# A change to a kernel

A Trainium2 kernel in raw Bass. Each change is traced through the code before it is run; then its result is given, and at the end why.

## The inputs

The reference program's inputs, by name, type and shape:

~~~text
x: float32 [6250, 512]
src: int32 [100000]
dst: int32 [100000]
L0_gnn_t_emb: float32 [256]
L0_gnn_W: float32 [512, 512]
L0_gnn_b: float32 [512]
L0_gnn_Wt: float32 [256, 512]
L0_gnn_bt: float32 [512]
L1_gnn_Wl1: float32 [512, 512]
L1_gnn_Wr1: float32 [512, 512]
L1_gnn_b1: float32 [512]
L1_gnn_Wl2: float32 [512, 512]
L1_gnn_Wr2: float32 [512, 512]
L1_gnn_b2: float32 [512]
~~~

## The kernel

This version passes the check below. Parts that the changes do not touch are left out, as marked.

~~~python
import concourse.bass as bass
from concourse import mybir
from contextlib import ExitStack
def gnn_resnorm(nc, x, src, dst, t_emb, w0, b0, wt, bt, wl1t, wr1t, b1, wl2t, wr2t, b2, out):
    fp32, f32r, bf16 = mybir.dt.float32, mybir.dt.float32r, mybir.dt.bfloat16
    i32, u16 = mybir.dt.int32, mybir.dt.uint16
    ALU, ACT = mybir.AluOpType, mybir.ActivationFunctionType
    N, D = x.shape
    E = src.shape[0]
    P = 128
    T = -(-N // P)
    TAIL = N - (T - 1) * P
    KD = D // P
    KE = t_emb.shape[0] // P
    EPS = 1e-5
    TILE_BITS = 63
    assert T + 1 <= TILE_BITS
    CH = 2
    GROUP = CH * P
    SLOTS = 8
    HR = 4
    NG = -(-(-(-E // GROUP)) // SLOTS) * SLOTS
    REAL = -(-E // GROUP)
    NBLK = NG // SLOTS
    PLANES = 3
    NC = NG * CH
    QC = 7
    CQ = NC // QC
    NW = NG // HR
    SB = -(-NG // P)
    PR = 3
    SORT_GAP = 6500
    FIN_LAG = 3
    DEV_LAG = FIN_LAG + 1
    NORM_LAG = DEV_LAG + 1
    STORE_LAG = NORM_LAG + 1
    HALVES = 2
    assert STORE_LAG == FIN_LAG + 3
    ROOT_WINDOWS = 0.75 * NW
    ROOTS_DONE = 42
    assert ROOTS_DONE * SLOTS // HR > ROOT_WINDOWS + 2 * SLOTS // HR
    NL = 3
    EC = -(-E // P)
    HB = 34
    EPAD = NG * GROUP
    NB, BT = 7, T // 7
    assert EC % HB == 0 and NB * BT == T and EC // HB % 2 == 1
    assert CQ * QC == NC and CQ <= P and NG - REAL == 1 and NBLK % 2 == 1 and EPAD > P * EC
    ctx = ExitStack()
    with ctx:
        def sb(name, shape, dt, scope=ctx):
            return scope.enter_context(nc.sbuf_tensor(name, shape, dt))
        def pb(name, shape, dt):
            return ctx.enter_context(nc.psum_tensor(name, shape, dt))
        def sem(name):
            return ctx.enter_context(nc.semaphore(name))
        src_rows = nc.dram_tensor("src_rows", [NG, GROUP], i32, kind="Internal").ap()
        dst_rows = nc.dram_tensor("dst_rows", [NG, GROUP], i32, kind="Internal").ap()
        tables = [nc.dram_tensor(f"table{n}", [(T + (n == 0)) * P, PLANES * D], bf16, kind="Internal").ap() for n in range(NL)]
        rows32 = [nc.dram_tensor(f"rows32_{n}", [(T + 2) * P, D], fp32, kind="Internal").ap() for n in range(1, NL)]
        X = sb("X", [P, T, D], fp32)
        idx_tab = sb("idx_tab", [P, NC], fp32)
        dst_tab = sb("dst_tab", [P, NC + CH], fp32)
        tile_base = sb("tile_base", [P, T + 1], fp32)
        ended = sb("ended", [1, 1 + SB * P], i32)
        rooted = sb("rooted", [1, 1 + P], i32)
        brow = sb("brow", [P, D], f32r)
        b1_all = sb("b1_all", [P, D], fp32)
        ones = sb("ones", [P, P], fp32)
        ident = sb("ident", [P, P], fp32)
        iota_row = sb("iota_row", [P, P], bf16)
        zeros = sb("zeros", [P, P], bf16)
        ident_b = sb("ident_b", [P, P], bf16)
        dinv = sb("dinv", [P, T], fp32)
        rcnt = sb("rcnt", [P, T], fp32)
        sums = sb("sums", [P, T], fp32)
        root = sb("root", [P, T], fp32)
        sqsum = sb("sqsum", [P, T], fp32)
        eps = sb("eps", [P, 1], fp32)
        unsorted = sb("unsorted", [1, 8], i32)
        idx_ring = sb("idx_ring", [P, 2 * SLOTS * CH], i32)
        early = ExitStack()
        dst_nat = sb("dst_nat", [P, EC], i32, early)
        dst_hi_i = sb("dst_hi_i", [P, EC], i32, early)
        dst_lo_i = sb("dst_lo_i", [P, EC], i32, early)
        dst_hi = sb("dst_hi", [P, EC], bf16, early)
        dst_lo = sb("dst_lo", [P, EC], bf16, early)
        iota_lo = sb("iota_lo", [P, P, HB], bf16, early)
        oh_lo = sb("oh_lo", [P, 2, P, HB], bf16, early)
        oh_hi = sb("oh_hi", [P, 2, T, HB], bf16, early)
        dst_next = sb("dst_next", [P, EC], i32, early)
        next_hi_i = sb("next_hi_i", [P, EC], i32, early)
        next_hi = sb("next_hi", [P, EC], bf16, early)
        falls = sb("falls", [P, EC], bf16, early)
        fall_sum = sb("fall_sum", [P, 1], fp32, early)
        hpad = sb("hpad", [1, EPAD - E], i32, early)
        early.close()
        mid = ExitStack()
        stage = sb("stage", [P, 2, BT, PLANES, D], bf16, mid)
        left_of = sb("left_of", [P, 2, D], fp32, mid)
        cnt = sb("cnt", [P, T], fp32, mid)
        n_t = sb("n_t", [P, T], fp32, mid)
        end_t = sb("end_t", [P, T], fp32, mid)
        grp_f = sb("grp_f", [P, 2, T], fp32, mid)
        grp_i = sb("grp_i", [P, 2, T], i32, mid)
        grp_s = sb("grp_s", [P, 2, T], i32, mid)
        end_g = sb("end_g", [P, T], fp32, mid)
        iota_t = sb("iota_t", [P, T + 1], fp32, mid)
        iota_s = sb("iota_s", [P, SB], fp32, mid)
        pick = sb("pick", [P, SB + 1, T], fp32, mid)
        ended_s = sb("ended_s", [P, SB], fp32, mid)
        ended_w = sb("ended_w", [P, 1], fp32, mid)
        rooted_w = sb("rooted_w", [P, 2], fp32, mid)
        win_last = sb("win_last", [P, 1], fp32, mid)
        src_nat = sb("src_nat", [P, QC, P], i32, mid)
        drow_nat = sb("drow_nat", [P, QC, P], i32, mid)
        src_f = sb("src_f", [P, QC, P], fp32, mid)
        drow_f = sb("drow_f", [P, QC, P], fp32, mid)
        late_wt = sb("late_wt", [P, KE, D], fp32, mid)
        tcol = sb("tcol", [P, KE, 2], fp32, mid)
        bin_row = sb("bin_row", [P, D], fp32, mid)
        b1_row = sb("b1_row", [P, D], fp32, mid)
        b2_row = sb("b2_row", [P, D], fp32, mid)
        b2_hi = sb("b2_hi", [P, D], fp32, mid)
        mid.close()
        oh = sb("oh", [P, SLOTS, CH, P], bf16)
        oh_next = sb("oh_next", [P, CH, P], bf16)
        W = sb("W", [P, 2, KD, D], fp32)
        selfbuf = sb("selfbuf", [P, PLANES * D // 2], fp32)
        planes = sb("planes", [P, HALVES * PLANES * D], bf16)
        left = sb("left", [P, D], fp32)
        agg = sb("agg", [P, D], fp32)
# ... lines 133 to 136 left out
        sort_gap = sb("sort_gap", [P, SORT_GAP], fp32, sort)
        sort_src = sb("sort_src", [P, EC], i32, sort)
        sort_dst = sb("sort_dst", [P, EC], i32, sort)
        sort_tile_i = sb("sort_tile_i", [P, EC], i32, sort)
        sort_tile = sb("sort_tile", [P, EC], fp32, sort)
        sort_skip = sb("sort_skip", [P, EC], fp32, sort)
        before = sb("before", [P, P], fp32, sort)
# ... lines 144 to 150 left out
        raw = sb("raw", [P, SLOTS, CH, PLANES * D], bf16)
        sum_ps = pb("sum_ps", [P, 2 * D], fp32)
        aggT_ps = pb("aggT_ps", [P, D], fp32)
# ... lines 154 to 156 left out
        hist_ps = root_ps
# ... lines 158 to 167 left out
        S = {n: sem(n) for n in names}
# ... lines 169 to 172 left out
        def tile_of_x(t1):
            return X2[:, bass.ds(t1 * D - D, D)]
        def column(per_node, t1):
            return per_node[:, bass.ds(t1 - 1, 1)]
        def product(t1):
            return prod_ps[:, bass.ds((t1 % PR) * D, D)]
        def sums_of(L, t1, cols=D):
            return sum_ps[:, bass.ds(((t1 + T * L) % 2) * D, cols)]
        def plane(t1, p):
            return planes[:, bass.ds((t1 % HALVES) * (PLANES * D) + p * D, D)]
        def ended_before(which, g, groups):
            return nc.values_load_multi_w_load_instructions(
                ended[0:1, bass.ds(g, groups + 1)], engines=[which], min_val=0, max_val=T,
                skip_runtime_bounds_check_because="a count of the T tiles, made by a sum of T comparisons")[1]
        def rooted_before(which, b):
            return nc.values_load_multi_w_load_instructions(
                rooted[0:1, bass.ds(b * (SLOTS // HR), SLOTS // HR + 1)], engines=[which], min_val=0, max_val=T + 1,
                skip_runtime_bounds_check_because="held between 0 and T + 1 when it is made")[1]
        def lagged(t1, lag):
            return nc.s_assert_within(t1 - lag, 1, T, skip_runtime_bounds_check_because="the first tiles are left out")
        def each(eng, first, end, part, most=T):
            with eng.If(end > first):
                with eng.Fori(first & TILE_BITS, end) as t:
                    part(nc.s_assert_within(t + 1, 1, most, skip_runtime_bounds_check_because="a tile of the graph"))
                eng.nop()
        def load_columns(eng, buf, skip):
            for p0, p1 in ((0, P // 16 * 14), (P // 16 * 14, P - 1)):
                eng.dma_start(buf[p0:p1, :], dst[p0 * EC + skip:p1 * EC + skip].rearrange("(p c) -> p c", c=EC)
                              ).then_inc(S["dst_loaded"], 16)
            left = E - (P - 1) * EC - skip
            eng.dma_start(buf[P - 1:P, 0:left], dst[E - left:E].rearrange("(a c) -> a c", a=1)
                          ).then_inc(S["dst_loaded"], 16)
            eng.wait_ge(S["pad_made"], 1)
            eng.dma_start(buf[P - 1:P, left:EC], hpad[0:1, 0:EC - left]).then_inc(S["dst_loaded"], 16)
        @block.sync
        def _(sp):
# ... lines 209 to 254 left out
            def load_weights(n, w, done):
                sp.dma_start(W[:, n, :, :], w.rearrange("(k p) d -> p k d", p=P)).then_inc(S[done], 16)
# ... lines 257 to 265 left out
            for L in range(NL):
# ... lines 267 to 277 left out
                def landed(blk, n):
                    fills = NBLK if n < SLOTS - 1 else NBLK - 1
                    sp.wait_ge(slot_full[n], blk * (16 * CH) + 16 * CH * (fills * L + 1))
                    sp.sem_inc(S["gathered"], 1)
                with sp.Fori(0, ROOTS_DONE) as blk:
# ... lines 283 to 290 left out
                for n in range(SLOTS - 1):
                    landed(NBLK - 1, n)
                sp.wait_ge(S["pe_done"], NG * (L + 1))
                sp.sem_inc(S["gathered"], 1)
        @block.gpsimd
        def _(pool):
# ... lines 297 to 309 left out
            nc.gpsimd.iota(iota_row[:, :], [[1, P]], base=0, channel_multiplier=0,
                           allow_small_or_imprecise_dtypes=True).then_inc(S["consts_made"], 1)
            pool.wait_ge(S["consts_made"], 1)
            nc.gpsimd.affine_select(out=ident[:, :], in_=ident[:, :], compare_op=ALU.not_equal, fill=1.0, base=0,
# ... lines 314 to 317 left out
            nc.gpsimd.iota(iota_s[:, :], [[P, SB]], base=0, channel_multiplier=1,
                           allow_small_or_imprecise_dtypes=True).then_inc(S["consts_made"], 1)
            pool.wait_ge(S["order_known"], 1)
            with pool.If(pool.value_load(unsorted[0:1, 0:1], min_val=0, max_val=EPAD) > 0):
# ... lines 322 to 326 left out
                with pool.Fori(0, EC) as c:
                    pool.wait_ge(S["sort_placed"], c + 1)
                    for k, rows in enumerate((src_rows, dst_rows)):
                        pool.sem_inc(S["sort_taken"], 1)
                        nc.gpsimd.indirect_dma_start(
                            out=rows.rearrange("g (e a) -> (g e) a", a=1),
                            out_offset=bass.IndirectOffsetOnAxis(ap=place_i[:, 0:1], axis=0),
                            in_=edge_val[:, k:k + 1], in_offset=None,
                            bounds_check=last_edge, oob_is_err=False).then_inc(S["sort_scattered"], 16)
                pool.wait_ge(S["sort_done"], 2)
            pool.nop()
            pool.wait_ge(S["zero_stored"], 16 * 5)
            for L in range(NL):
# ... lines 340 to 342 left out
                else:
                    pool.wait_ge(S["planes_stored"], 16 * (T * L + STORE_LAG + HALVES))
                def gather(blk, half, groups):
                    pool.wait_ge(S["idx_copied"], blk + (NBLK * L + 1))
                    for n in range(groups):
                        pool.wait_ge(S["pe_done"], blk * SLOTS + (NG * L + n + 1))
                        pool.sem_inc(S["slot_claimed"], 1)
                        for j in range(CH):
                            at = (half * SLOTS + n) * CH + j
                            nc.gpsimd.indirect_dma_start(
                                out=raw[:, n, j, :], out_offset=None, in_=tables[L][:, :],
                                in_offset=bass.IndirectOffsetOnAxis(ap=idx_ring[:, at:at + 1], axis=0),
                            ).then_inc(slot_full[n], 16)
# ... lines 356 to 361 left out
        def _(dve):
            v = nc.vector
            count = [0]
            def link(ins):
                count[0] += 1
                ins.then_inc(S["chain"], 1)
                dve.wait_ge(S["chain"], count[0])
            def split_bias(row, high, low):
                link(v.tensor_copy(high[0:2, :].bitcast(f32r), row[0:2, :]))
                link(v.tensor_tensor(low[0:2, :], row[0:2, :], high[0:2, :], ALU.subtract))
                link(v.tensor_scalar(high[0:2, :], high[0:2, :], ident[0:2, 0:1], None, ALU.mult))
                v.scalar_tensor_tensor(brow[0:2, :], low[0:2, :], ident[0:2, 1:2], high[0:2, :], ALU.mult,
                                       ALU.add).then_inc(S["bias_made"], 1)
            dve.sem_inc(S["prod_read"], PR)
            dve.sem_inc(S["mean_ready"], DEV_LAG)
# ... lines 377 to 390 left out
            v.scalar_tensor_tensor(falls[:, :], next_hi[:, :], 0.0, falls[:, :], ALU.is_ge, ALU.mult,
                                   accum_out=fall_sum[:, :]).then_inc(S["order_read"], 1)
            dve.wait_ge(S["consts_made"], 1)
            dve.wait_ge(S["order_ps"], 1)
            v.tensor_copy(unsorted[0:1, 0:1], aggT_ps[0:1, 0:1]).then_inc(S["order_known"], 1)
            def one_hots(b, half):
                dve.wait_ge(S["oh_used"], b + 1)
                lo_b = dst_lo[:, bass.ds(b * HB, HB)].unsqueeze(1).to_broadcast([P, P, HB])
                hi_b = dst_hi[:, bass.ds(b * HB, HB)].unsqueeze(1).to_broadcast([P, T, HB])
                v.tensor_tensor(oh_lo[:, half, :, :], iota_lo[:, :, :], lo_b, ALU.is_equal)
                v.tensor_tensor(oh_hi[:, half, :, :], iota_lo[:, 0:T, :], hi_b,
                                ALU.is_equal).then_inc(S["oh_ready"], 1)
# ... lines 403 to 410 left out
            link(v.tensor_scalar(rcnt[:, :], cnt[:, :], 1.0, None, ALU.max))
            v.tensor_scalar(dinv[:, :], cnt[:, :], 1.0, None, ALU.add).then_inc(S["deg_made"], 1)
            link(v.reciprocal(rcnt[:, :], rcnt[:, :]))
            dve.wait_ge(S["deg_made"], 2)
# ... lines 415 to 420 left out
            dve.wait_ge(S["order_known"], 1)
            with dve.If(dve.value_load(unsorted[0:1, 0:1], min_val=0, max_val=EPAD) > 0):
                dve.wait_ge(S["sort_loaded"], 32)
                dve.wait_ge(S["sort_consts"], 1)
                v.tensor_scalar(sort_tile_i[:, :], sort_dst[:, :], 7, None,
                                ALU.arith_shift_right).then_inc(S["sort_made"], 1)
                dve.wait_ge(S["sort_made"], 1)
                v.tensor_copy(sort_tile[:, :], sort_tile_i[:, :]).then_inc(S["sort_made"], 1)
                dve.wait_ge(S["sort_made"], 2)
                v.tensor_scalar(sort_skip[:, :], sort_tile[:, :], 0.0, float(2 * EPAD), ALU.is_lt,
                                ALU.mult).then_inc(S["sort_done"], 1)
                dve.wait_ge(S["sort_done"], 1)
                with dve.Fori(0, EC) as c:
                    col = bass.ds(c, 1)
                    v.tensor_scalar(sort_oh[:, :], iota_t[:, 0:T], sort_tile[:, col], None,
                                    ALU.is_equal).then_inc(S["sort_oh_made"], 1)
                    v.tensor_copy(edge_val[:, 0:1], sort_src[:, col])
                    v.tensor_copy(edge_val[:, 1:2], sort_dst[:, col])
                    dve.wait_ge(S["sort_ranked"], c + 1)
                    v.tensor_tensor(sort_at[:, 0, :], aggT_ps[:, 0:T], grp_f[:, 0, :],
                                    ALU.add).then_inc(S["sort_read"], 1)
                    dve.wait_ge(S["sort_read"], c * 3 + 1)
                    v.scalar_tensor_tensor(sort_at[:, 1, :], sort_at[:, 0, :], 1.0, sort_oh[:, :], ALU.mult, ALU.mult,
                                           accum_out=place[:, :]).then_inc(S["sort_read"], 1)
                    dve.wait_ge(S["sort_read"], c * 3 + 2)
                    v.tensor_tensor(place_i[:, :], place[:, :], sort_skip[:, col],
                                    ALU.add).then_inc(S["sort_read"], 1)
                    dve.wait_ge(S["sort_read"], c * 3 + 3)
                    dve.sem_inc(S["sort_placed"], 1)
                    dve.wait_ge(S["sort_counted"], c + 1)
                    dve.wait_ge(S["sort_scattered"], (c + 1) * 32)
                dve.sem_inc(S["sort_done"], 1)
            dve.nop()
            link(v.tensor_copy(grp_i[:, 1, :], grp_f[:, 1, :]))
            link(v.tensor_scalar(grp_s[:, 1, :], grp_i[:, 1, :], 8, None, ALU.arith_shift_right))
            v.tensor_scalar(win_last[:, :], iota_s[:, 0:1], float(HR), float(HR - 1), ALU.mult, ALU.add)
            link(v.tensor_scalar(rooted_w[:, 1:2], iota_s[:, 0:1], -1.0 / ROOT_WINDOWS, 1.0 - 1.0 / ROOT_WINDOWS,
                                 ALU.mult, ALU.add))
            link(v.tensor_scalar(rooted_w[:, 1:2], rooted_w[:, 1:2], 0.0, None, ALU.max))
            link(v.tensor_tensor(rooted_w[:, 1:2], rooted_w[:, 1:2], rooted_w[:, 1:2], ALU.mult))
            link(v.tensor_scalar(rooted_w[:, 1:2], rooted_w[:, 1:2], float(-T), float(T + 1), ALU.mult, ALU.add))
            link(v.tensor_scalar(end_g[:, :], grp_s[:, 1, :], 0.0, float(REAL - 1), ALU.max, ALU.min))
            for q in range(SB):
                v.tensor_scalar(pick[:, q, :], end_g[:, :], iota_s[:, q:q + 1], 0.0, ALU.is_le,
                                ALU.add, accum_out=ended_s[:, q:q + 1])
            link(v.tensor_scalar(pick[:, SB, :], end_g[:, :], win_last[:, :], 0.0, ALU.is_le, ALU.add,
                                 accum_out=ended_w[:, :]))
            link(v.tensor_scalar(rooted_w[:, 0:1], ended_w[:, :], 1.0, rooted_w[:, 1:2], ALU.add, ALU.max))
            v.tensor_scalar(rooted_w[:, 0:1], rooted_w[:, 0:1], float(T + 1), None,
                            ALU.min).then_inc(S["ended_made"], 1)
            dve.wait_ge(S["rows_loaded"], 32)
            v.tensor_copy(drow_f[0:CQ, :, :], drow_nat[0:CQ, :, :])
            v.tensor_scalar(src_f[0:CQ, :, :], src_nat[0:CQ, :, :], 0.0, float(N - 1), ALU.max,
                            ALU.min).then_inc(S["rows_cast"], 1)
            def biases():
                dve.wait_ge(S["bias_ps"], 1)
                dve.wait_ge(S["consts_made"], 2)
                v.tensor_copy(ident_b[:, :], ident[:, :])
                v.tensor_copy(bin_row[0:1, :], selfT_ps[0:1, :]).then_inc(S["b0_made"], 1)
                split_bias(b2_row, b2_hi, b2_row)
                dve.wait_ge(S["b1_all_ps"], 1)
                v.tensor_copy(b1_all[:, :], sum_ps[:, D:2 * D])
                dve.wait_ge(S["ended_ps"], 1)
                v.tensor_copy(ended[0:1, 1:1 + SB * P], hist_ps[0:1, 0:SB * P])
                v.tensor_copy(rooted[0:1, 1:1 + P], aggT_ps[0:1, 0:P])
            def edge_tables():
                dve.wait_ge(S["src_ps"], 1)
                v.tensor_copy(idx_tab[:, 0:4 * CQ], tmp_ps[0][:, 0:4 * CQ])
                v.tensor_copy(idx_tab[:, 4 * CQ:NC], tmp_ps[1][:, 0:NC - 4 * CQ]).then_inc(S["tabs_made"], 1)
                dve.wait_ge(S["dst_ps"], 1)
                v.tensor_copy(dst_tab[:, 0:4 * CQ], tmp_ps[2][:, 0:4 * CQ])
                v.tensor_copy(dst_tab[:, 4 * CQ:NC], tmp_ps[3][:, 0:NC - 4 * CQ]).then_inc(S["tabs_made"], 1)
            def low_plane(t):
                dve.wait_ge(S["middle_made"], t + 1)
                b, k = t // BT, t % BT
                v.tensor_tensor(stage[:, b % 2, k, 2, :], left_of[:, t % 2, :], stage[:, b % 2, k, 1, :],
                                ALU.subtract).then_inc(S["staged"], 1)
            for t in range(T):
                dve.wait_ge(S["high_made"], t + 1)
                if t > 1:
                    dve.wait_ge(S["staged"], t - 1)
                v.scalar_tensor_tensor(left_of[:, t % 2, :], X[:, t, :], dinv[:, t:t + 1],
                                       stage[:, t // BT % 2, t % BT, 0, :], ALU.mult,
                                       ALU.subtract).then_inc(S["left_made"], 1)
                if t > 0:
# ... lines 506 to 515 left out
            def own_rows(L, r):
                with dve.If(r > 1):
                    prev = nc.s_assert_within(r - 1, 1, T, skip_runtime_bounds_check_because="round 1 is left out")
                    dve.wait_ge(S["root_ready"], r + (T + 1) * (L - 1))
                    if L == 1:
                        v.tensor_tensor(tile_of_x(prev), root_ps[:, :], b1_all[:, :],
                                        ALU.add).then_inc(S["root_added"], 1)
                    else:
                        v.tensor_tensor(tile_of_x(prev), root_ps[:, :], tile_of_x(prev),
                                        ALU.add).then_inc(S["root_added"], 1)
                dve.nop()
            def finish(L, t1):
# ... lines 528 to 532 left out
                if L == 1:
                    v.tensor_tensor(tile_of_x(t1), product(t1), tile_of_x(t1), ALU.add).then_inc(S["prod_read"], 1)
                    return
                v.scalar_tensor_tensor(tile_of_x(t1), product(t1), 1.0, tile_of_x(t1), ALU.mult, ALU.add,
                                       accum_out=column(sums, t1)).then_inc(S["prod_read"], 1)
                dve.wait_ge(S["prod_read"], t1 + (T * L + PR))
                v.tensor_scalar(column(sums, t1), column(sums, t1), -1.0 / D, None,
                                ALU.mult).then_inc(S["mean_ready"], 1)
            def norm(L, t1):
                ends = L // 2 * T
                dve.wait_ge(S["root_taken"], t1 + (ends + NORM_LAG))
                v.reciprocal(column(root, t1), column(root, t1)).then_inc(S["rstd_ready"], 1)
                dve.wait_ge(S["rstd_ready"], t1 + (ends + NORM_LAG))
                v.tensor_scalar(tile_of_x(t1), tile_of_x(t1), column(sums, t1), column(root, t1), ALU.add,
                                ALU.mult).then_inc(S["norm_ready"], 1)
            def split(L, t1):
                rows = tile_of_x(t1) if L == 0 else hbuf[:, :]
                tile = t1 + (T * L + STORE_LAG)
                dve.wait_ge(S["high_ready"], tile)
                if L == 1:
                    dve.wait_ge(S["h_ready"], t1 + (DEV_LAG + 1))
                dve.wait_ge(S["planes_ready"], tile)
                v.tensor_tensor(left[:, :], rows, plane(t1, 0), ALU.subtract).then_inc(S["split_step"], 1)
                dve.wait_ge(S["split_step"], tile * 2 - 1)
                v.tensor_copy(plane(t1, 1), left[:, :]).then_inc(S["split_step"], 1)
                dve.wait_ge(S["split_step"], tile * 2)
                v.tensor_tensor(plane(t1, 2), left[:, :], plane(t1, 1), ALU.subtract).then_inc(S["planes_ready"], 1)
            for L in range(NL):
                if L == 2:
                    dve.wait_ge(S["x_reloaded"], 16 * T)
                def one_hot(to, chunk, tile):
                    v_out = v.tensor_scalar(to, iota_row[:, :], tile_base[:, bass.ds(tile, 1)],
                                            dst_tab[:, bass.ds(chunk, 1)], ALU.add, ALU.is_equal)
                    return v_out
                def tile_end(g, t1):
                    dve.wait_ge(S["next_used"], t1 + T * L)
                    one_hot(oh_next[:, 0, :], g * CH, t1)
                    one_hot(oh_next[:, 1, :], g * CH + 1, t1).then_inc(S["next_made"], 1)
                    if L == 0:
                        v.tensor_tensor(tile_of_x(t1), selfT_ps[:, :], tile_of_x(t1),
                                        ALU.add).then_inc(S["x_biased"], 1)
                    with dve.If(t1 > FIN_LAG):
                        finish(L, lagged(t1, FIN_LAG))
                    dve.nop()
                    if L != 1:
                        with dve.If(t1 > NORM_LAG):
                            norm(L, lagged(t1, NORM_LAG))
                        dve.nop()
                    if L < 2:
                        lag = (STORE_LAG, DEV_LAG + 1)[L]
                        with dve.If(t1 > lag):
                            split(L, lagged(t1, lag))
                        dve.nop()
                def one_hots(g, n, tile):
                    dve.wait_ge(S["pe_done"], g + (NG * L + 1))
                    one_hot(oh[:, n, 0, :], g * CH, tile)
                    one_hot(oh[:, n, 1, :], g * CH + 1, tile).then_inc(S["oh_made"], 1)
                def groups(b):
                    ends = ended_before(mybir.EngineType.DVE, b * SLOTS, SLOTS)
                    if L > 0:
                        rounds = rooted_before(mybir.EngineType.DVE, b)
                    for n in range(SLOTS):
                        g = b * SLOTS + n
                        if L > 0 and n % HR == 0:
                            each(dve, rounds[n // HR], rounds[n // HR + 1], lambda r: own_rows(L, r), T + 1)
                        one_hots(g + 1, (n + 1) % SLOTS, ends[n + 1])
                        each(dve, ends[n], ends[n + 1], lambda t1: tile_end(g, t1))
# ... lines 600 to 629 left out
        def _(act):
# ... lines 631 to 643 left out
            def middle_plane(t):
                act.wait_ge(S["left_made"], t + 1)
                a.activation(stage[:, t // BT % 2, t % BT, 1, :], left_of[:, t % 2, :],
                             ACT.Copy).then_inc(S["middle_made"], 1)
# ... lines 648 to 657 left out
            def next_indices(to_half, of_block):
                a.activation(idx_ring[:, bass.ds(to_half * (SLOTS * CH), SLOTS * CH)],
                             idx_tab[:, bass.ds(of_block * (SLOTS * CH), SLOTS * CH)],
                             ACT.Copy).then_inc(S["idx_copied"], 1)
# ... lines 662 to 667 left out
            def take_transposed(L, t1):
                act.wait_ge(S["aggT_done"], t1 + T * L)
                a.activation(aggT[:, :], aggT_ps[:, :], ACT.Copy).then_inc(S["aggT_ready"], 1)
            def tile_end(L, t1):
                scale = (dinv, rcnt, rcnt)[L]
                with act.If(t1 > 1):
                    take_transposed(L, lagged(t1, 1))
                act.nop()
                act.wait_ge(S["sum_ready"], t1 + T * L)
                a.activation(agg[:, :], sums_of(L, t1), ACT.Copy,
                             scale=scale[:, bass.ds(t1 - 1, 1)]).then_inc(S["agg_ready"], 1)
                if L == 0:
                    act.dma_start(own_planes, tables[0][bass.ds(t1 * P, P), :]).then_inc(S["self_loaded"], 16)
                if L == 1:
                    with act.If(t1 > DEV_LAG + 1):
                        store_planes(L, lagged(t1, DEV_LAG + 1))
                    act.nop()
                    with act.If(t1 > DEV_LAG):
                        high_plane(L, lagged(t1, DEV_LAG))
                    act.nop()
                    return
                with act.If(t1 > DEV_LAG):
                    deviation(L, lagged(t1, DEV_LAG))
                act.nop()
                with act.If(t1 > STORE_LAG):
                    if L == 0:
                        store_planes(L, lagged(t1, STORE_LAG))
                    else:
                        store(lagged(t1, STORE_LAG))
                act.nop()
                if L == 0:
                    with act.If(t1 > NORM_LAG):
                        high_plane(L, lagged(t1, NORM_LAG))
                    act.nop()
            def own_rows(L, r):
                act.wait_ge(S["selfT_done"], r + (T + 2) * (L - 1))
                a.activation(selfT[:, :], selfT_ps[:, :], ACT.Copy).then_inc(S["selfT_ready"], 1)
                act.dma_start(selfbuf[:, 0:D], rows32[L - 1][bass.ds(r * P, P), :]).then_inc(S["self_loaded"], 16)
            def deviation(L, t1):
                act.wait_ge(S["mean_ready"], t1 + (L // 2 * T + DEV_LAG))
                a.activation(hbuf[:, :], tile_of_x(t1), ACT.Square, bias=column(sums, t1),
                             accum_out=column(sqsum, t1)).then_inc(S["squares_made"], 1)
                act.wait_ge(S["squares_made"], t1 + (L // 2 * T + DEV_LAG))
                a.activation(column(root, t1), column(sqsum, t1), ACT.Sqrt, scale=1.0 / D,
                             bias=eps[:, 0:1]).then_inc(S["root_taken"], 1)
            def high_plane(L, t1):
                tile = t1 + (T * L + STORE_LAG)
                if L == 0:
                    act.wait_ge(S["norm_ready"], t1 + STORE_LAG)
                    a.activation(plane(t1, 0), tile_of_x(t1), ACT.Copy).then_inc(S["high_ready"], 1)
                    act.dma_start(rows32[0][bass.ds(t1 * P - P, P), :], tile_of_x(t1)).then_inc(S["x_stored"], 16)
                    return
                act.wait_ge(S["prod_read"], t1 + (T * L + PR))
                act.wait_ge(S["h_stored"], (t1 + DEV_LAG) * 16)
                act.wait_ge(S["planes_ready"], tile)
                a.activation(hbuf[:, :], tile_of_x(t1), ACT.Relu).then_inc(S["h_ready"], 1)
                a.activation(plane(t1, 0), tile_of_x(t1), ACT.Relu).then_inc(S["high_ready"], 1)
                act.wait_ge(S["h_ready"], t1 + (DEV_LAG + 1))
                act.dma_start(rows32[1][bass.ds(t1 * P - P, P), :], hbuf[:, :]).then_inc(S["h_stored"], 16)
                act.wait_ge(S["high_ready"], tile)
                act.dma_start(tile_of_x(t1), rows32[0][bass.ds(t1 * P - P, P), :]).then_inc(S["x_reloaded"], 16)
            def store_planes(L, t1):
                act.wait_ge(S["planes_ready"], t1 + (T * L + STORE_LAG + 1))
                act.wait_ge(S["planes_stored"], t1 * 16 + (T * L + STORE_LAG + HALVES - 1) * 16)
                act.dma_start(tables[L + 1][bass.ds(t1 * P - P, P), :],
                              planes[:, bass.ds((t1 % HALVES) * (PLANES * D), PLANES * D)]
                              ).then_inc(S["planes_stored"], 16)
            def store(t1):
                act.wait_ge(S["norm_ready"], t1 + (T + STORE_LAG))
                full = nc.s_assert_within(t1, 1, T - 1, skip_runtime_bounds_check_because="not the last tile")
                act.dma_start(out[bass.ds(full * P - P, P), :], tile_of_x(full)).then_inc(S["out_stored"], 16)
            for L in range(NL):
                if L == 1:
# ... lines 741 to 749 left out
                def groups(b):
                    ends = ended_before(mybir.EngineType.Activation, b * SLOTS, SLOTS)
                    if L > 0:
                        rounds = rooted_before(mybir.EngineType.Activation, b)
                    for n in range(SLOTS):
                        if L > 0 and n % HR == 0:
                            each(act, rounds[n // HR], rounds[n // HR + 1], lambda r: own_rows(L, r), T + 1)
                        each(act, ends[n], ends[n + 1], lambda t1: tile_end(L, t1))
                    act.wait_ge(S["gathered"], b * SLOTS + (NG * L + SLOTS))
                    next_indices((b + L) % 2, (b + 2) % NBLK)
                with act.Fori(0, NBLK) as b:
# ... lines 761 to 791 left out
        def _(pe):
            mm = nc.tensor.matmul
            def clear(bank, cols):
                return mm(bank[:, 0:cols], zeros[:, :], zeros[:, 0:1].to_broadcast([P, cols]), start=True, stop=False,
                          skip_group_check=True)
# ... lines 797 to 799 left out
            pe.sem_inc(S["pe_done"], SLOTS)
            pe.sem_inc(S["next_used"], 1)
            pe.sem_inc(S["prod_ready"], FIN_LAG)
            pe.wait_ge(S["consts_made"], 2)
            pe.wait_ge(S["order_read"], 1)
            mm(aggT_ps[0:1, 0:1], fall_sum[:, :], ones[:, 0:1], start=True, stop=True).then_inc(S["order_ps"], 1)
            clear(hist_ps, T)
            def count(b, half):
                pe.wait_ge(S["oh_ready"], b + 1)
                for c in range(HB):
                    last = mm(hist_ps[:, 0:T], oh_lo[:, half, :, c], oh_hi[:, half, :, c], start=False, stop=False,
                              skip_group_check=True)
                last.then_inc(S["oh_used"], 1)
            with pe.Fori(0, EC // HB - 1, 2) as b:
                count(b, 0)
                count(b + 1, 1)
            count(EC // HB - 1, 0)
            mm(hist_ps[:, 0:T], zeros[:, :], zeros[:, 0:T], start=False, stop=True,
               skip_group_check=True).then_inc(S["hist_done"], 1)
            pe.wait_ge(S["deg_made"], 1)
            mm(tmp_ps[0][:, 0:T], ones[:, :], cnt[:, :], start=True, stop=True).then_inc(S["total_ps"], 1)
            pe.wait_ge(S["order_known"], 1)
            with pe.If(pe.value_load(unsorted[0:1, 0:1], min_val=0, max_val=EPAD) > 0):
                clear(aggT_ps, T)
                with pe.Fori(0, EC) as c:
                    pe.wait_ge(S["sort_oh_made"], c + 1)
                    mm(aggT_ps[:, 0:T], before[:, :], sort_oh[:, :], start=False, stop=True,
                       skip_group_check=True).then_inc(S["sort_ranked"], 1)
                    pe.wait_ge(S["sort_read"], c * 3 + 1)
                    mm(aggT_ps[:, 0:T], not_before[:, :], sort_oh[:, :], start=False, stop=True,
                       skip_group_check=True).then_inc(S["sort_counted"], 1)
            pe.nop()
            pe.wait_ge(S["loads_done"], 16 * (6 + 2 * KE))
            for k in range(KE):
                mm(selfT_ps[0:2, :], tcol[:, k, :], late_wt[:, k, :], start=(k == 0), stop=False)
            mm(selfT_ps[0:2, :], ones[0:2, 0:2], bin_row[0:2, :], start=False, stop=True).then_inc(S["bias_ps"], 1)
            mm(sum_ps[:, D:2 * D], ones[0:1, :], b1_row[0:1, :], start=True, stop=True).then_inc(S["b1_all_ps"], 1)
            pe.wait_ge(S["b0_made"], 1)
            mm(selfT_ps[:, :], ones[0:1, :], bin_row[0:1, :], start=True, stop=True).then_inc(S["b0_all_ps"], 1)
            pe.wait_ge(S["ended_made"], 1)
            for q in range(SB):
                nc.tensor.transpose(hist_ps[0:1, q * P:(q + 1) * P], ended_s[:, q:q + 1], ident[:, :])
            nc.tensor.transpose(aggT_ps[0:1, 0:P], rooted_w[:, 0:1], ident[:, :]).then_inc(S["ended_ps"], 1)
            pe.wait_ge(S["rows_cast"], 1)
            for rows, banks, done in ((src_f, tmp_ps[0:2], "src_ps"), (drow_f, tmp_ps[2:4], "dst_ps")):
                for q in range(QC):
                    last = nc.tensor.transpose(banks[q // 4][:, q % 4 * CQ:(q % 4 + 1) * CQ], rows[0:CQ, q, :],
                                               ident[0:CQ, 0:CQ])
                last.then_inc(S[done], 1)
            pe.wait_ge(S["tabs_made"], 2)
            def tile_end(L, n, t1):
                tile = t1 + T * L
                if L == 0:
                    pe.wait_ge(S["self_loaded"], t1 * 16)
                    for p in range(PLANES):
                        last = mm(sums_of(L, t1), ident_b[:, :], own_planes[:, p * D:(p + 1) * D], start=False,
                                  stop=(p == PLANES - 1), skip_group_check=True)
                    last.then_inc(S["sum_ready"], 1)
                else:
                    mm(sums_of(L, t1, 1), zeros[:, :], zeros[:, 0:1], start=False, stop=True,
                       skip_group_check=True).then_inc(S["sum_ready"], 1)
                pe.wait_ge(S["next_made"], tile)
                add_rows(sums_of(L, t1 + 1), oh_next, n, True).then_inc(S["next_used"], 1)
                with pe.If(t1 > 1):
                    weigh(L, lagged(t1, 1))
                pe.nop()
                pe.wait_ge(S["agg_ready"], tile)
                for k in range(KD):
                    last = nc.tensor.transpose(aggT_ps[:, k * P:(k + 1) * P], agg[:, k * P:(k + 1) * P], ident[:, :])
                last.then_inc(S["aggT_done"], 1)
            def weigh(L, t1):
                pe.wait_ge(S["wl_loaded"], 16 * (L + 1))
                pe.wait_ge(S["prod_read"], t1 + T * L)
                pe.wait_ge(S["aggT_ready"], t1 + T * L)
                by_weights(product(t1), aggT, 0, S["prod_ready"], True)
            def add_rows(bank, of, n, fresh):
                for j in range(CH):
                    for p in range(PLANES):
                        last = mm(bank, of[:, j, :], raw[:, n, j, p * D:(p + 1) * D], start=fresh, stop=False,
                                  skip_group_check=True)
                        fresh = False
                return last
            def by_weights(out_ps, xT, n, done, open_bank):
                for k in range(KD):
                    last = mm(out_ps, xT[:, k * P:(k + 1) * P], W[:, n, k, :], start=(open_bank and k == 0),
                              stop=(k == KD - 1))
                last.then_inc(done, 1)
            def own_rows(L, r):
                pe.wait_ge(S["root_added"], r + (T * (L - 1) + FIN_LAG))
                pe.wait_ge(S["selfT_ready"], r + (T + 1) * (L - 1))
                if L == 2:
                    mm(root_ps[:, :], ones[0:2, :].bitcast(f32r), brow[0:2, :], start=True, stop=False)
                by_weights(root_ps[:, :], selfT, 1, S["root_ready"], L == 1)
                pe.wait_ge(S["self_loaded"], (r + (T + 1 + (T + 2) * (L - 1) + 1)) * 16)
                transpose_own()
            def transpose_own():
                for k in range(KD):
                    last = nc.tensor.transpose(selfT_ps[:, k * P:(k + 1) * P], selfbuf[:, k * P:(k + 1) * P],
                                               ident[:, :])
                last.then_inc(S["selfT_done"], 1)
            clear(sums_of(0, 1), D)
            for L in range(NL):
                if L == 0:
                    pe.wait_ge(S["bias_made"], 1)
                else:
                    pe.wait_ge(S["wr_loaded"], 16 * L)
                    pe.wait_ge(S["self_loaded"], (T + 1 + (T + 2) * (L - 1) + 1) * 16)
                    transpose_own()
                def groups(b):
                    ends = ended_before(mybir.EngineType.PE, b * SLOTS, SLOTS)
                    if L > 0:
                        rounds = rooted_before(mybir.EngineType.PE, b)
                    for n in range(SLOTS):
                        g = b * SLOTS + n
                        if L > 0 and n % HR == 0:
                            each(pe, rounds[n // HR], rounds[n // HR + 1], lambda r: own_rows(L, r), T + 1)
                        pe.wait_ge(S["oh_made"], g + ((NG + 1) * L + 1))
                        pe.wait_ge(S["gathered"], g + (NG * L + 1))
                        with pe.If(ends[n + 1] > ends[n]):
                            add_rows(sums_of(L, ends[n] + 1), oh[:, n, :, :], n, False)
                            with pe.Fori(ends[n] & TILE_BITS, ends[n + 1]) as t:
                                tile_end(L, n, nc.s_assert_within(
                                    t + 1, 1, T, skip_runtime_bounds_check_because="a tile of the graph"))
                            mm(sums_of(L, ends[n + 1] + 1, 1), zeros[:, :], zeros[:, 0:1], start=False, stop=False,
                               skip_group_check=True).then_inc(S["pe_done"], 1)
                        with pe.Else():
                            add_rows(sums_of(L, ends[n] + 1), oh[:, n, :, :], n, False).then_inc(S["pe_done"], 1)
                        pe.nop()
                with pe.Fori(0, NBLK) as b:
                    groups(b)
                weigh(L, T)
_INS = ['x', 'src', 'dst', 'L0_gnn_t_emb', 'L0_gnn_W', 'L0_gnn_b', 'L0_gnn_Wt', 'L0_gnn_bt', 'L1_gnn_Wl1', 'L1_gnn_Wr1',
        'L1_gnn_b1', 'L1_gnn_Wl2', 'L1_gnn_Wr2', 'L1_gnn_b2']
_TRANSPOSED = ('L1_gnn_Wl1', 'L1_gnn_Wr1', 'L1_gnn_Wl2', 'L1_gnn_Wr2')
def build(nc, arrays):
    args = [nc.dram_tensor(f"in_{n}", arrays[f"in_{n}"].shape, mybir.dt.from_np(arrays[f"in_{n}"].dtype),
                           kind="ExternalInput").ap() for n in _INS]
    out = nc.dram_tensor("out_0", arrays["in_x"].shape, mybir.dt.float32, kind="ExternalOutput").ap()
    gnn_resnorm(nc, *args, out)
def kernel(**inputs):
    import numpy as np
    import concourse.bacc as bacc
    from concourse.bass_utils import run_bass_kernel_spmd
    nc = bacc.Bacc("TRN2", target_bir_lowering=False, num_devices=1)
    arrays = {}
    for n in _INS:
        w = np.asarray(inputs[n])
        arrays[f"in_{n}"] = np.ascontiguousarray(w.T if n in _TRANSPOSED else w)
    build(nc, arrays)
    return run_bass_kernel_spmd(nc, [arrays], core_ids=[0]).results[0]["out_0"]
~~~

## The check

Each version is built for the chip and then run in the instruction-level simulator with its race detector on. The run must end, and the outputs must be finite and agree with the reference within bounds. A version can fail by a data race, a semaphore race, a deadlock, NaN or inf, wrong values, a read of memory that it has not written, or a refusal by the build. The simulator fills memory that was never written with NaN and refuses most reads of bytes that still belong to an earlier tile. The race detector takes semaphore waits and drains, with what follows from them, as order. Queue order serves between TensorE's matmuls and transposes, except in the row-tile case below; on another engine it does not order a compute instruction's write after an earlier compute instruction's read, whatever the distance. It also counts as data races, when nothing orders them, two engines on one PSUM bank and 32-partition quadrant, reads included; two matmuls from different row tiles of one tiling mode into one bank and quadrant; and two Pool instructions in which different Q7 cores both read or both write the same 16 partitions, the cores being counted from each operand's start partition. A wait on an engine's compute instruction covers its earlier compute instructions. Most reads of SBUF or PSUM bytes last written under another tensor's name are refused, padding included.

## Change 1, to the kernel above

~~~diff
--- before.py
+++ after.py
@@ -29,6 +29,8 @@
     NW = NG // HR
     SB = -(-NG // P)
     PR = 3
+    WHOLE = (SB - 1) * P
+    assert WHOLE < NG and 2 * NG - WHOLE <= D and P + WHOLE <= D
     SORT_GAP = 6500
     FIN_LAG = 3
     DEV_LAG = FIN_LAG + 1
@@ -63,6 +65,7 @@
         dst_tab = sb("dst_tab", [P, NC + CH], fp32)
         tile_base = sb("tile_base", [P, T + 1], fp32)
         ended = sb("ended", [1, 1 + SB * P], i32)
+        halfway = sb("halfway", [1, NG], i32)
         rooted = sb("rooted", [1, 1 + P], i32)
         brow = sb("brow", [P, D], f32r)
         b1_all = sb("b1_all", [P, D], fp32)
@@ -105,9 +108,12 @@
         grp_i = sb("grp_i", [P, 2, T], i32, mid)
         grp_s = sb("grp_s", [P, 2, T], i32, mid)
         end_g = sb("end_g", [P, T], fp32, mid)
+        end_c = sb("end_c", [P, T], fp32, mid)
+        iota_c = sb("iota_c", [P, SB], fp32, mid)
+        halfway_s = sb("halfway_s", [P, SB], fp32, mid)
         iota_t = sb("iota_t", [P, T + 1], fp32, mid)
         iota_s = sb("iota_s", [P, SB], fp32, mid)
-        pick = sb("pick", [P, SB + 1, T], fp32, mid)
+        pick = sb("pick", [P, 2 * SB + 1, T], fp32, mid)
         ended_s = sb("ended_s", [P, SB], fp32, mid)
         ended_w = sb("ended_w", [P, 1], fp32, mid)
         rooted_w = sb("rooted_w", [P, 2], fp32, mid)
@@ -452,6 +458,8 @@
                 dve.sem_inc(S["sort_done"], 1)
             dve.nop()
             link(v.tensor_copy(grp_i[:, 1, :], grp_f[:, 1, :]))
+            v.tensor_scalar(grp_s[:, 0, :], grp_i[:, 1, :], 7, None, ALU.arith_shift_right)
+            v.tensor_scalar(iota_c[:, :], iota_s[:, :], float(CH), None, ALU.mult)
             link(v.tensor_scalar(grp_s[:, 1, :], grp_i[:, 1, :], 8, None, ALU.arith_shift_right))
             v.tensor_scalar(win_last[:, :], iota_s[:, 0:1], float(HR), float(HR - 1), ALU.mult, ALU.add)
             link(v.tensor_scalar(rooted_w[:, 1:2], iota_s[:, 0:1], -1.0 / ROOT_WINDOWS, 1.0 - 1.0 / ROOT_WINDOWS,
@@ -459,10 +467,13 @@
             link(v.tensor_scalar(rooted_w[:, 1:2], rooted_w[:, 1:2], 0.0, None, ALU.max))
             link(v.tensor_tensor(rooted_w[:, 1:2], rooted_w[:, 1:2], rooted_w[:, 1:2], ALU.mult))
             link(v.tensor_scalar(rooted_w[:, 1:2], rooted_w[:, 1:2], float(-T), float(T + 1), ALU.mult, ALU.add))
+            v.tensor_scalar(end_c[:, :], grp_s[:, 0, :], 0.0, float(CH * REAL - 1), ALU.max, ALU.min)
             link(v.tensor_scalar(end_g[:, :], grp_s[:, 1, :], 0.0, float(REAL - 1), ALU.max, ALU.min))
             for q in range(SB):
                 v.tensor_scalar(pick[:, q, :], end_g[:, :], iota_s[:, q:q + 1], 0.0, ALU.is_le,
                                 ALU.add, accum_out=ended_s[:, q:q + 1])
+                v.tensor_scalar(pick[:, SB + 1 + q, :], end_c[:, :], iota_c[:, q:q + 1], 0.0, ALU.is_le,
+                                ALU.add, accum_out=halfway_s[:, q:q + 1])
             link(v.tensor_scalar(pick[:, SB, :], end_g[:, :], win_last[:, :], 0.0, ALU.is_le, ALU.add,
                                  accum_out=ended_w[:, :]))
             link(v.tensor_scalar(rooted_w[:, 0:1], ended_w[:, :], 1.0, rooted_w[:, 1:2], ALU.add, ALU.max))
@@ -481,7 +492,9 @@
                 dve.wait_ge(S["b1_all_ps"], 1)
                 v.tensor_copy(b1_all[:, :], sum_ps[:, D:2 * D])
                 dve.wait_ge(S["ended_ps"], 1)
-                v.tensor_copy(ended[0:1, 1:1 + SB * P], hist_ps[0:1, 0:SB * P])
+                v.tensor_copy(ended[0:1, 1:1 + NG], hist_ps[0:1, 0:NG])
+                v.tensor_copy(halfway[0:1, 0:WHOLE], aggT_ps[0:1, P:P + WHOLE])
+                v.tensor_copy(halfway[0:1, WHOLE:NG], hist_ps[0:1, NG:2 * NG - WHOLE])
                 v.tensor_copy(rooted[0:1, 1:1 + P], aggT_ps[0:1, 0:P])
             def edge_tables():
                 dve.wait_ge(S["src_ps"], 1)
@@ -837,8 +850,11 @@
             pe.wait_ge(S["b0_made"], 1)
             mm(selfT_ps[:, :], ones[0:1, :], bin_row[0:1, :], start=True, stop=True).then_inc(S["b0_all_ps"], 1)
             pe.wait_ge(S["ended_made"], 1)
-            for q in range(SB):
+            for q in range(SB - 1):
                 nc.tensor.transpose(hist_ps[0:1, q * P:(q + 1) * P], ended_s[:, q:q + 1], ident[:, :])
+                nc.tensor.transpose(aggT_ps[0:1, (q + 1) * P:(q + 2) * P], halfway_s[:, q:q + 1], ident[:, :])
+            mm(hist_ps[0:1, WHOLE:NG], ended_s[:, SB - 1:SB], ident[:, 0:NG - WHOLE], start=True, stop=True)
+            mm(hist_ps[0:1, NG:2 * NG - WHOLE], halfway_s[:, SB - 1:SB], ident[:, 0:NG - WHOLE], start=True, stop=True)
             nc.tensor.transpose(aggT_ps[0:1, 0:P], rooted_w[:, 0:1], ident[:, :]).then_inc(S["ended_ps"], 1)
             pe.wait_ge(S["rows_cast"], 1)
             for rows, banks, done in ((src_f, tmp_ps[0:2], "src_ps"), (drow_f, tmp_ps[2:4], "dst_ps")):
@@ -847,7 +863,7 @@
                                                ident[0:CQ, 0:CQ])
                 last.then_inc(S[done], 1)
             pe.wait_ge(S["tabs_made"], 2)
-            def tile_end(L, n, t1):
+            def tile_end(L, n, t1, half):
                 tile = t1 + T * L
                 if L == 0:
                     pe.wait_ge(S["self_loaded"], t1 * 16)
@@ -859,7 +875,12 @@
                     mm(sums_of(L, t1, 1), zeros[:, :], zeros[:, 0:1], start=False, stop=True,
                        skip_group_check=True).then_inc(S["sum_ready"], 1)
                 pe.wait_ge(S["next_made"], tile)
-                add_rows(sums_of(L, t1 + 1), oh_next, n, True).then_inc(S["next_used"], 1)
+                with pe.If(half + 1 > t1):
+                    add_chunk(sums_of(L, t1 + 1), oh_next, n, 0, True)
+                    add_chunk(sums_of(L, t1 + 1), oh_next, n, 1, False).then_inc(S["next_used"], 1)
+                with pe.Else():
+                    add_chunk(sums_of(L, t1 + 1), oh_next, n, 1, True).then_inc(S["next_used"], 1)
+                pe.nop()
                 with pe.If(t1 > 1):
                     weigh(L, lagged(t1, 1))
                 pe.nop()
@@ -872,12 +893,10 @@
                 pe.wait_ge(S["prod_read"], t1 + T * L)
                 pe.wait_ge(S["aggT_ready"], t1 + T * L)
                 by_weights(product(t1), aggT, 0, S["prod_ready"], True)
-            def add_rows(bank, of, n, fresh):
-                for j in range(CH):
-                    for p in range(PLANES):
-                        last = mm(bank, of[:, j, :], raw[:, n, j, p * D:(p + 1) * D], start=fresh, stop=False,
-                                  skip_group_check=True)
-                        fresh = False
+            def add_chunk(bank, of, n, j, fresh):
+                for p in range(PLANES):
+                    last = mm(bank, of[:, j, :], raw[:, n, j, p * D:(p + 1) * D], start=(fresh and p == 0), stop=False,
+                              skip_group_check=True)
                 return last
             def by_weights(out_ps, xT, n, done, open_bank):
                 for k in range(KD):
@@ -916,14 +935,20 @@
                         pe.wait_ge(S["oh_made"], g + ((NG + 1) * L + 1))
                         pe.wait_ge(S["gathered"], g + (NG * L + 1))
                         with pe.If(ends[n + 1] > ends[n]):
-                            add_rows(sums_of(L, ends[n] + 1), oh[:, n, :, :], n, False)
+                            add_chunk(sums_of(L, ends[n] + 1), oh[:, n, :, :], n, 0, False)
+                            half = pe.value_load(halfway[0:1, bass.ds(g, 1)], min_val=0, max_val=T)
+                            with pe.If(ends[n] + 1 > half):
+                                add_chunk(sums_of(L, ends[n] + 1), oh[:, n, :, :], n, 1, False)
+                            pe.nop()
                             with pe.Fori(ends[n] & TILE_BITS, ends[n + 1]) as t:
                                 tile_end(L, n, nc.s_assert_within(
-                                    t + 1, 1, T, skip_runtime_bounds_check_because="a tile of the graph"))
+                                    t + 1, 1, T, skip_runtime_bounds_check_because="a tile of the graph"), half)
                             mm(sums_of(L, ends[n + 1] + 1, 1), zeros[:, :], zeros[:, 0:1], start=False, stop=False,
                                skip_group_check=True).then_inc(S["pe_done"], 1)
                         with pe.Else():
-                            add_rows(sums_of(L, ends[n] + 1), oh[:, n, :, :], n, False).then_inc(S["pe_done"], 1)
+                            for j in range(CH):
+                                last = add_chunk(sums_of(L, ends[n] + 1), oh[:, n, :, :], n, j, False)
+                            last.then_inc(S["pe_done"], 1)
                         pe.nop()
                 with pe.Fori(0, NBLK) as b:
                     groups(b)
~~~

### Trace

1. The diff in order.
- Constants: `WHOLE = (SB - 1) * P` and an assert.
- SBUF: `halfway` [1, NG] i32 permanent. In `mid`: `end_c`, `iota_c`, `halfway_s`, and `pick` from SB+1 to 2*SB+1 planes.
- DVE preparation: `grp_s[:, 0, :]`, `iota_c`, `end_c`, and SB more counts into `halfway_s`.
- DVE `biases`: `ended` copies NG columns instead of SB*P; two copies fill `halfway` from `aggT_ps` and `hist_ps`.
- PE preparation: three pairs of transposes, then two small matmuls into `hist_ps`.
- PE main loop: `add_rows` becomes `add_chunk`; branches on `half` skip chunks. `next_used` and `pe_done` stay on the last matmul of each path.

2. Sizes. NC = 16*NBLK must divide by 7, CQ <= 128 and NBLK is odd, with ROOTS_DONE = 42 below NBLK. So NBLK = 49, NG = 392, REAL = 391, SB = 4, CQ = 112, EC = 782 = 34*23. WHOLE = 384. The new assert asks 384 < 392, 400 <= D and 512 <= D. `W` and the `sum_ps` slices fit D = 512, one 2 KiB bank of fp32, so P + WHOLE = 512 fits exactly. T is a multiple of 7 under 63; T = 56 would make the visible tensors overrun about 208 KiB, so T = 49 is the likely value.

3. Do the new DVE operands have ordered producers? `grp_s[:, 0, :]` reads `grp_i[:, 1, :]` after a `link`. `iota_c` reads `iota_s`, which the old `win_last` also reads two lines on. Neither carries an increment, but the next `link(v.tensor_scalar(grp_s[:, 1, :]...` does, and its wait covers earlier DVE instructions. `end_c` is read after `link(... end_g ...)`. `halfway_s` is followed by the linked `pick[:, SB, :]` and later by `ended_made`. The Trainium skill's VectorE page says a same-engine read after write needs a wait; every one has it. Any earlier use of `grp_s[:, 0, :]` would be in left-out lines.

4. Indices: `pick[:, SB + 1 + q, :]` runs 5 to 8 of 9 planes; plane 4 remains the window count. No overlap.

5. Meaning of the counts. `grp_i >> 7` is the chunk of a tile's end, clamped to 0..781; `>> 8` is its group, clamped to 0..390. min(max(x>>7,0),781)>>1 equals the group clamp, so -1 for empty leading tiles gives 0 in both. `iota_c` = 2g. Thus `halfway[g]` counts tiles ended by chunk 0 of group g, and ends[n] <= half <= ends[n+1].

6. Is any needed chunk skipped? Take ends[n] = 5, ends[n+1] = 8, half = 6. Tile 6 adds chunk 0; `ends[n] + 1 > half` is 6 > 6, false, so chunk 1 is skipped: tile 6 ended in chunk 0. In `tile_end` t1 = 6, 7 > 6 holds: tile 7 gets both chunks. t1 = 7: 7 > 7 fails: tile 7 ended in chunk 1, so tile 8 needs chunk 1 only. t1 = 8: tile 9 gets chunk 1 only. With half = 5, tile 6 adds both chunks and tile 7 only chunk 1. With half = 8, tiles 7, 8 and 9 take both. An end stored exclusively would only place a boundary end one chunk later, and the next tile then starts there. All right values.

7. Accumulation bits. The skipping branch begins with `add_chunk(..., 1, True)`, whose p = 0 matmul has start=True over all D columns. The other begins with chunk 0 fresh, then chunk 1 with start=False. Each new bank is therefore cleared once, as the PSUM page of the Trainium skill requires of a group's first matmul. In the Else path of `groups`, both chunks add with False, as before.

8. Semaphores. `next_used` rises once in either branch, on the last matmul that reads `oh_next`. `pe_done` still comes from the trailing zero matmul or the last of chunk 1. The old unconditional reads left no wait behind; the `oh_made` and `gathered` waits precede both paths. Raw slots and one-hots are released no earlier than their last read.

9. New PE preparation. `ended_s[:, 3:4]` against `ident[:, 0:8]` gives output [1, 8] at columns 384..391, entries 0..7; the `halfway_s` one lands at 392..399. Operands are fp32 SBUF with fp32 PSUM out, and the sums are count times 1, exact. start=True clears bits, not data, so the transposed columns 0..383 survive. `aggT_ps` gets 128..511 then 0..127, as non-overlapping outputs. The old code read four successive transposes from one bank the same way.

10. PSUM collisions? PE starts these after `ended_made`, which follows DVE's histogram reads and its sort and `unsorted` reads of `aggT_ps`. DVE copies wait `ended_ps`, on the last PE instruction, covering all earlier ones. The next PE write to `aggT_ps` is in `tile_end`, after `next_made`, a DVE main-loop increment that covers the copies. `hist_ps` is `root_ps`, rewritten in round L = 1. Closed.

11. Is everything read in `ended` still written? The last block reads ds(384, 9), that is 384..392; the copy writes 1..392. The columns dropped, 393..512, are read by no printed line. Entry 0 is set in left-out lines, untouched.

12. Is `halfway` written before PE's load? Columns 0..383 and 384..391 cover NG. The load in group g follows `pe.wait_ge(S["oh_made"], ...)`, raised by DVE in its main loop after `biases()`. No later writer exists. The load has a dynamic offset inside an If, while `ended_before` shows a dynamic offset and `unsorted` shows `pe.value_load`; the value stays within 0..T. One more register per group is needed.

13. Aliasing. `mid` shares bytes with `early` and with later tensors. With T = 49, `iota_t` moves from about byte 49260 to 49488 of the shared region, still within `next_hi_i` (48416..51544), so Pool's write needs the ordering it needed before. `drow_f` ends near 65854, up from 64842. Sort tensors start near 40448 + 26000 = 66448 if lines 133 to 136 hold three [P, D] fp32 buffers; the bias rows overlap the sort area before and after. Those loads' waits are left out, so this cannot be fully settled.

14. Raw over `mid`: does a gather overwrite `halfway_s` while PE reads it? A gather needs `idx_copied`; the index table needs `src_ps`, issued by PE after those reads. DVE's own uses of `mid` end before the tables are made or are ordered as before. `mid` still ends below raw. Permanent growth is 1568 bytes; the total cannot be formed exactly, though the visible sum leaves several KiB.

15. Weighing. No fault is found in values, counts or order. The riskiest new access is PE's `halfway` load, closed by the `oh_made` wait; behind it stand the shifted `mid` addresses, which depend on unseen lines. The forecast is a pass.

Verdict before the run: it passes the check (chance of passing: 84 in 100).

### Result

The version passed the check. It also gave the right result on a Trainium2 chip.

## Why change 1 passed

A near version failed with a data race:

~~~text
RaceCondition: Single-core race (core 0)
WRITE(pick) without proper synchronization with prior op WRITE(pick) which is DVE instruction #76, but this WRITE is only synchronized with DVE instructions through #75.
Prior Instruction I-1287 : DVE TensorScalarPtr wait:S[chain]>=17 out=[dt.float32@pick_set:[[245, 128], [1, 49]], dt.float32@ended_s_set:[[4, 128], [1, 1]]] in=[dt.float32@end_g_set:[[49, 128], [1, 49]], dt.float32@iota_s_set:[[4, 128], [1, 1]], 0] op0=AluOpType.is_le reverse0=False op1=AluOpType.add reverse1=False apply_transpose=False is_tensor_scalar_addr=False is_scalar_tensor_tensor=False is_tensor_tensor_scan=False negate_second_output=False 
[cut]
~~~

From that version to this one:

~~~diff
--- before.py
+++ after.py
@@ -114,5 +114,5 @@
         iota_t = sb("iota_t", [P, T + 1], fp32, mid)
         iota_s = sb("iota_s", [P, SB], fp32, mid)
-        pick = sb("pick", [P, SB + 1, T], fp32, mid)
+        pick = sb("pick", [P, 2 * SB + 1, T], fp32, mid)
         ended_s = sb("ended_s", [P, SB], fp32, mid)
         ended_w = sb("ended_w", [P, 1], fp32, mid)
@@ -473,5 +473,5 @@
                 v.tensor_scalar(pick[:, q, :], end_g[:, :], iota_s[:, q:q + 1], 0.0, ALU.is_le,
                                 ALU.add, accum_out=ended_s[:, q:q + 1])
-                v.tensor_scalar(pick[:, q, :], end_c[:, :], iota_c[:, q:q + 1], 0.0, ALU.is_le,
+                v.tensor_scalar(pick[:, SB + 1 + q, :], end_c[:, :], iota_c[:, q:q + 1], 0.0, ALU.is_le,
                                 ALU.add, accum_out=halfway_s[:, q:q + 1])
             link(v.tensor_scalar(pick[:, SB, :], end_g[:, :], win_last[:, :], 0.0, ALU.is_le, ALU.add,
~~~

The tight place is the `for q in range(SB)` loop, where DVE runs eight `v.tensor_scalar` counts with no `link` between them. Each writes a full plane of `pick` as well as its `accum_out`. In the passing version the counts against `end_g` write planes 0 to 3, those against `end_c` write `pick[:, SB + 1 + q, :]`, planes 5 to 8, and the linked window count takes plane 4. No two unwaited instructions share bytes, and `pick` has 2 * 4 + 1 = 9 planes to hold them.

The near version sent the `end_c` count to `pick[:, q, :]`. Its message names I-1287, the `end_g` count with `ended_s` as accumulator, as DVE instruction #76, and says that the later write to `pick` is synchronized only through #75. The later instruction is not printed; likely it is the `end_c` count of the same `q`. The printed 245 = 5 * 49 confirms SB = 4 and T = 49.

The rule comes from the message: DVE issue order alone does not order two writes of the same bytes. The VectorE page measures the same-engine read after write and does not state this case. The near version on a chip: not run.

The chunk skipping holds because both `halfway` and `ended` come from the same ends in `grp_i[:, 1, :]`, under clamps that agree as step 5 shows, and each new bank is opened by one start=True matmul.

The trace in hindsight. The forecast was right. Step 4 decided it: "plane 4 remains the window count. No overlap." Step 3 closed the later reads through the linked instructions and `ended_made`.

Step 13 is false in its addresses. "from about byte 49260 to 49488" should be 49064 to 49292, packed as that step packs `next_hi_i`; "ends near 65854, up from 64842" should be 65640, up from 64628. The overlap it draws stands, since 49292 lies within 48416 to 51544. Step 14's "`mid` still ends below raw" is false as worded: the visible permanent tensors take about 118000 bytes and `raw` takes 49152, so to stay within 208 KiB `raw` must start below about byte 45840 of the shared region, while `mid` runs past 65640. The order that step 14 gives through `src_ps` is therefore needed.

Step 13 also rested on left-out lines 133 to 136 and on unseen load waits, step 11 on the unseen setting of entry 0, and step 14 on a total not formed. The pass settles the total of step 14, and the others for the simulator only on the paths that this run took; T = 49 is confirmed by the message.

To carry over. When a change adds a Vector instruction beside an unwaited one that writes a scratch output only for its accumulator, check that the scratch outputs are disjoint as well as the accumulators.
